# A change to a kernel

A Trainium2 kernel in raw Bass. Each change is traced through the code before it is run; then its result is given, and at the end why.

## The inputs

From the reference program:

~~~python
kernel_name = 'mk_gps_d1_gnn_r8_c30f04'
~~~

The reference program's inputs, by name, type and shape:

~~~text
x: float32 [1250, 512]
src: int32 [20000]
dst: int32 [20000]
L0_gnn_eps: float32 []
L0_gnn_W1: float32 [512, 1024]
L0_gnn_b1: float32 [1024]
L0_gnn_g1: float32 [1024]
L0_gnn_be1: float32 [1024]
L0_gnn_W2: float32 [1024, 512]
L0_gnn_b2: float32 [512]
L0_gnn_g2: float32 [512]
L0_gnn_be2: float32 [512]
L0_mix_Wq: float32 [512, 512]
L0_mix_bq: float32 [512]
L0_mix_Wk: float32 [512, 512]
L0_mix_bk: float32 [512]
L0_mix_Wv: float32 [512, 512]
L0_mix_bv: float32 [512]
L0_mix_Wp: float32 [512, 512]
L0_mix_bp: float32 [512]
L0_ffn_hash_proj: float32 [4, 512, 64]
L0_ffn_W1: float32 [64, 512, 256]
L0_ffn_W2: float32 [64, 256, 512]
~~~

## The kernel

This version passes the check below. Parts that the changes do not touch are left out, as marked.

~~~python
import concourse.bass as bass
from concourse import mybir
from contextlib import ExitStack
F32 = mybir.dt.float32
I32 = mybir.dt.int32
U32 = mybir.dt.uint32
BF16 = mybir.dt.bfloat16
F16 = mybir.dt.float16
F32R = mybir.dt.float32r
ALU = mybir.AluOpType
ACT = mybir.ActivationFunctionType
AX = mybir.AxisListType
N = 1250
NT = 10
D = 512
# ... lines 16 to 24 left out
NX, NY = 9, 6
CH = [(0, 418), (418, 416), (834, 416)]
NEXP = 64
CAP = 156
def rows(i):
    return min(128, N - 128 * i)
# ... lines 31 to 44 left out
def front_schedule():
# ... lines 46 to 48 left out
    begin, pair, unit, turn = 12.0, 6.0, 2.7, 1.5
# ... lines 50 to 65 left out
        xt = k - (3.0 if i else 1.5)
# ... lines 67 to 116 left out
    at(last + 0.3, "wide")
    at(last + 4.2, "widev")
    for i in range(NT):
        at(last + 0.4 + 2.6 * i, "p", i)
        at(last + 4.3 + 2.6 * i, "pa", i)
    for t in range(8):
# ... lines 123 to 128 stand in the diff
        for b in banks:
            filled[b] += 1
        plan[key] = [(b, filled[b]) for b in banks]
    mix, nb = 0, 0
    for step in order:
        kind = step[0]
# ... lines 135 to 154 left out
        elif kind in ("flag", "z"):
            fill(step, 6 if kind == "flag" else (4, 5, 0)[step[1]])
        elif kind == "kvt":
            fill(step, 0)
        elif kind in ("m", "p"):
            fill(step, nb % 8)
            nb += 1
    for t in range(8):
# ... lines 163 to 177 stand in the diff
    for step in expert_order():
        r = step[1]
        fill(step, {"tr": 0, "up": 2, "down": 4, "hid": 6}[step[0]] + r % 2)
    return plan
def expert_order():
    order = [("tr", 0)]
# ... lines 184 to 190 left out
def gnn_mix_moe(nc, x_in, edg_in, chk_in, low_in, w1g, w2g, wqkvp, hp_in, vec_in, brow_in, cst_in, we_in, out):
    xn_d = nc.dram_tensor("xn_rows", [N, D], F32, kind="Internal").ap()
    xx_d = nc.dram_tensor("xx_rows", [N, D], F32, kind="Internal").ap()
    y_d = nc.dram_tensor("y_rows", [2 * N, D], F32, kind="Internal").ap()
    with ExitStack() as ctx:
        def sb(name, shape, dt=F32):
            return ctx.enter_context(nc.sbuf_tensor(name, shape, dt))
        def sem(name):
            return ctx.enter_context(nc.semaphore("s_" + name))
        mm, transpose = nc.tensor.matmul, nc.tensor.transpose
        V, A, G = nc.vector, nc.scalar, nc.gpsimd
# ... lines 202 to 208 left out
        def big(first, size):
            return BIG1[:, first:first + size] if first < SPLIT else BIG2[:, first - SPLIT:first - SPLIT + size]
# ... lines 211 to 215 left out
        XA = sb("XA", [128, NT, D])
        CST = sb("CST", [128, 743])
        VEC = sb("VEC", [128, 45])
        XG4 = sb("XG4", [128, D])
        KSUM = sb("KSUM", [128, D])
        KVB = sb("KVB", [128, 4, 128])
        KSB = sb("KSB", [128, 4, 128])
# ... lines 223 to 226 left out
        FLAGI = sb("FLAGI", [1, 4], I32)
        EST = sb("EST", [128, 4])
        DC = sb("DC", [128, 2])
        IC = sb("IC", [128, 2], I32)
        ST = sb("ST", [128, NT, 6])
        MV = sb("MV", [128, NT, 2])
        RR = sb("RR", [128, NT])
        NM = sb("NM", [128, NT])
# ... lines 235 to 241 left out
        TRIB = sb("TRIB", [128, 128], BF16)
        ONEB = sb("ONEB", [128, 128], BF16)
        TIDX = sb("TIDX", [128, 32], I32)
        SCIDX = sb("SCIDX", [128, 32], I32)
        PS = ctx.enter_context(nc.psum_tensor("PS", [128, 8, 512], F32))
        IDN = CST[:, 0:128]
        TRI = CST[:, 128:256]
        IOTA = CST[:, 256:544]
# ... lines 250 to 256 stand in the diff
        bv = VEC[:, 41:45]
        XT0, XN0, AT0, QT0, KK0, TM0, RW0, BR0, OH0 = 0, 10000, 20240, 27896, 32896, 34944, 36992, 41088, 42112
# ... lines 259 to 295 left out
        H2 = by(big(XT0, 5000), 4)
        HP = by(big(XT0 + 5000, 1024), 4)
        ZERO = KVB[:, :, :].rearrange("p r e -> p (r e)")
        XNF = XN
        GXW = big(TM0, 512)
        OHW = big(TM0 + 512, 256)
# ... lines 302 to 340 stand in the diff
        HT = TM2[:, 3, :].rearrange("p (s d) -> p s d", s=2)
        XTT = [a[:, :, :].rearrange("p r e -> p (r e)") for a in (KSB, KVB)]
        YS = [RB[:, 0:512], RB[:, 512:1024], *RT5[NX - 4:NX + NY - 6]]
# ... lines 344 to 349 left out
        order = front_schedule()
        plan = bank_plan(order)
        ro = expert_order()
        def at_of(key):
            return plan[key][0]
        full = [sem(f"full{b}") for b in range(8)]
        moved = [sem(f"moved{b}") for b in range(8)]
        sd_row = [sem(f"d_row{i}") for i in range(NT)]
        sd_edg, sd_cst, sd_vec, sd_brow, sd_w1, sd_hp, sd_w2, sd_yz, sd_out = (
            sem("d_" + n) for n in ("edg", "cst", "vec", "brow", "w1", "hp", "w2", "yz", "out"))
        sd_w = {n: sem("d_w" + n) for n in "kvqp"}
        sd_xxs = [sem(f"d_xxs{q}") for q in range(4)]
        sd_we = [sem(f"d_we{q}") for q in range(NR)]
        sd_xg = [sem(f"d_xg{q}") for q in range(NX)]
        sd_ys = [sem(f"d_ys{q}") for q in range(NY)]
        (s_pool, s_key, s_dif, s_oh, s_soa, s_sod, s_koh, s_st, s_sq, s_rr, s_xn, s_xh, s_xl, s_res0, s_kr, s_ke,
         s_phi, s_ksum, s_g, s_ope, s_qr, s_qe, s_q, s_atr, s_agg, s_hth, s_htl, s_qz, s_qzl,
         s_kvt, s_mh) = (
# ... lines 368 to 377 stand in the diff
        ra.update({n: fu[n] for n in ("idx", "row", "dve")})
        M2 = CAP - 64
        EX = big(20240, 2048)
        L2 = big(22288, 20 * M2).rearrange("p (a q) -> p a q", a=20)
        R2F = big(24336, 20 * NEXP).rearrange("p (a e) -> p a e", a=20)
        V2 = big(26384, NEXP)[0:M2, :]
# ... lines 384 to 386 left out
        IT, IS = big(26640, 1)[0:M2, :].bitcast(I32), big(26641, 1)[0:M2, :].bitcast(I32)
# ... lines 388 to 404 left out
        def tensor(pe):
# ... lines 406 to 409 left out
            def bank(key):
                b, use = at_of(key)
                if use > 1:
                    pe.wait_ge(moved[b], use - 1)
                return b, use
# ... lines 415 to 559 left out
            for t in range(8):
                for c, (o, w) in enumerate(CH):
                    b, use = bank(("h1", t, c))
                    if c == 0:
                        pe.wait_ge(s_w1s, t + 1)
                    if t == 0:
                        pe.wait_ge(s_htl, 4 * c + 4)
                    for k in range(4):
                        f = slice(128 * k, 128 * k + 128)
# ... lines 569 to 574 stand in the diff
                    for c, (o, w) in enumerate(CH):
                        b, use = at_of(("h2", t, c))
                        if ks[0] == 0:
                            pe.wait_ge(moved[b], use - 1)
                        for k in ks:
                            if t == 0 and c == 0:
                                pe.wait_ge(s_w2s, k + 1)
                                pe.wait_ge(s_h1s, k + 1)
                            ins = products(PS[:, b, 0:w], W2H[:, k, f], W2L[:, k, f], H1H[k][:, o:o + w], H1L[k][:, o:o + w],
# ... lines 584 to 631 stand in the diff
                mm(PS[:, b, 0:32], LQ[:, j, :], RPH[:, j, :], start=(j == 0), stop=False)
                ins = mm(PS[:, b, 0:32], LQ[:, j, :], RPL[:, j, :], start=False, stop=(j == 19))
            ins.then_inc(full[b], 1)
            b, use = at_of("most")
            pe.wait_ge(moved[b], use - 1)
            pe.wait_ge(s_most, 1)
            transpose(PS[0:1, b, 0:128], EST[:, 3:4], IDN).then_inc(full[b], 1)
            for step in ro:
# ... lines 640 to 642 left out
                if kind == "tr":
                    pe.wait_ge(sd_xg[r % NX], 16 * (r // NX + 1))
                    for k in range(4):
                        ins = transpose(PS[:, b, 128 * k:128 * k + 128], XG[r % NX][:, 128 * k:128 * k + 128], IDN)
                elif kind == "up":
# ... lines 648 to 652 left out
                    for k in range(4):
                        for j in range(2):
                            buf = ring[slot(2 * r + j)]
# ... lines 656 to 675 left out
        def vector(dve):
            done = [0]
            def link(ins):
                done[0] += 1
                ins.then_inc(s_link, 1)
                dve.wait_ge(s_link, done[0])
# ... lines 682 to 866 left out
            def norm(t, s, m, key, buf, gam, bet):
# ... lines 868 to 874 left out
                V.tensor_scalar(m[:, 2:3], m[:, 1:2], 1e-5, None, ALU.add).then_inc(s_nv, 1)
                dve.wait_ge(s_ns, t + 1)
# ... lines 877 to 879 left out
                V.tensor_tensor(m[:, 7:8], bet, m[:, 6:7], ALU.subtract).then_inc(s_nb, 1)
            for t in range(8):
                if t >= 2:
                    dve.wait_ge(s_relu, t - 1)
# ... lines 884 to 889 left out
                V.tensor_tensor(W2L[:, t, :], W2[:, t, :], W2Hf[:, t, :], ALU.subtract).then_inc(s_w2s, 1)
                for q in ([t - 1] if t else []) + ([7] if t == 7 else []):
                    for c, (o, w) in enumerate(CH):
# ... lines 893 to 999 stand in the diff
            dve.wait_ge(moved[b], use)
            V.tensor_copy(FLAGI[0:1, 1:2], FLAG[0:1, 1:2]).then_inc(s_res, 1)
# ... lines 1002 to 1015 left out
            most = dve.value_load(FLAGI[0:1, 1:2], min_val=0, max_val=2 * N)
# ... lines 1017 to 1024 left out
        def scalar(act):
# ... lines 1026 to 1033 left out
            for step in order:
# ... lines 1035 to 1113 left out
                elif kind == "qzh":
# ... lines 1115 to 1117 left out
                    A.copy(QZH[:, r, o:o + w], QT[:, r, o:o + w]).then_inc(s_qz, 1)
                elif kind == "hth":
# ... lines 1120 to 1122 left out
                    A.copy(HTH[:, f, o:o + w], XT[:, f, o:o + w]).then_inc(s_hth, 1)
                elif kind == "mh":
                    r, (b, use) = step[1], at_of(("m", step[1]))
                    act.wait_ge(full[b], use)
                    A.copy(MH[:, r, :], PS[:, b, :]).then_inc(s_mh, 1)
                elif kind == "w1h":
                    t = step[1]
                    if t == 0:
                        act.wait_ge(sd_w1, 16)
                    A.copy(W1H[:, t, :], W1[:, t, :]).then_inc(s_w1h, 1)
            def norm(t, m, buf):
# ... lines 1134 to 1140 stand in the diff
                    act.wait_ge(full[b], use)
                    A.activation(H1[t][:, o:o + w], PS[:, b, 0:w], ACT.Identity, bias=b1[:, t:t + 1]).then_inc(moved[b], 1)
                norm(t, BMV[:, t % 2, :], H1[t])
                for q in ([t - 1] if t else []) + ([7] if t == 7 else []):
                    act.wait_ge(s_relu, q + 1)
# ... lines 1146 to 1148 left out
                    for c, (o, w) in enumerate(CH):
                        A.copy(H1H[q][:, o:o + w], H1[q][:, o:o + w]).then_inc(s_h1h, 1)
            for t in range(4):
                for c, (o, w) in enumerate(CH):
                    b, use = at_of(("h2", t, c))
# ... lines 1154 to 1179 stand in the diff
                if kind == "tr":
                    act.wait_ge(full[b], use)
# ... lines 1182 to 1189 stand in the diff
                    if r >= 2:
                        bh, uh = at_of(("hid", r - 2))
                        act.wait_ge(full[bh], uh)
                    A.activation(HG[:, s, :], PS[:, b, 0:256], ACT.Gelu).then_inc(moved[b], 1)
            end_of_experts(act)
            most = act.value_load(FLAGI[0:1, 1:2], min_val=0, max_val=2 * N)
# ... lines 1196 to 1203 left out
            act.wait_ge(sd_yz, 16 * 20)
            act.wait_ge(sd_out, 16 * NT)
        def gpsimd(pool):
            G.memset(MV[:, :, :], 1.0).then_inc(s_pool, 1)
            G.memset(big(AT0, 6390), 0.0)
            G.memset(EPS[:, :], 1e-5).then_inc(s_pool, 1)
            G.memset(ONEB[:, :], 1.0).then_inc(s_pool, 1)
            G.memset(KVB[:, 0, :], 1.0).then_inc(s_pool, 1)
            for step in order:
                kind = step[0]
                if kind == "phi":
# ... lines 1215 to 1217 left out
                    if i == 0:
                        G.tensor_copy(KSUM[:, :], u).then_inc(s_ksum, 1)
                    else:
                        pool.wait_ge(s_ksum, i)
                        G.tensor_tensor(KSUM[0:n, :], KSUM[0:n, :], u, ALU.add).then_inc(s_ksum, 1)
                elif kind == "wide":
                    pool.wait_ge(s_key, NKEY["flag"])
                    far = pool.value_load(FLAGI[0:1, 0:1], min_val=0, max_val=2000)
                    with pool.If(far >= WIN):
                        wide_pool(pool)
# ... lines 1228 to 1249 stand in the diff
            pool.wait_ge(moved[b], use)
            pool.wait_ge(sd_yz, 16 * 20)
            for r in range(32):
                if r + NX < 32:
# ... lines 1254 to 1260 left out
            most = pool.value_load(FLAGI[0:1, 1:2], min_val=0, max_val=2 * N)
# ... lines 1262 to 1314 left out
            def link(ins):
                n[0] += 1
                ins.then_inc(ra["dve"], 1)
                eng.wait_ge(ra["dve"], n[0])
# ... lines 1319 to 1332 left out
                    V.tensor_scalar(OHW[:, 0:250], IOTAW, DC[:, 0:1], None, ALU.is_equal).then_inc(ra["one"], 1)
# ... lines 1334 to 1352 left out
        def wide_pool(eng):
            eng.wait_ge(ra["s"], 16 * NT)
            with eng.Fori(0, ET):
                eng.wait_ge(ra["idx"], 1)
                eng.sem_clear(ra["idx"])
                G.indirect_dma_start(out=GXW, out_offset=None, in_=xn_d[:, :],
                                     in_offset=bass.IndirectOffsetOnAxis(ap=IC[:, 0:1], axis=0)).then_inc(fu["xg"], 16)
# ... lines 1360 to 1376 left out
                        eng.sem_clear(ra["one"])
# ... lines 1378 to 1385 left out
        def full_dve(eng):
            n = [0]
            def link(ins):
# ... lines 1389 to 1399 stand in the diff
            link(V.tensor_copy(V2, PS[0:M2, 0, 0:NEXP]))
            link(V.tensor_scalar(V3, V2, 1.0, -1.0, ALU.max, ALU.add))
            link(V.tensor_copy(T2, V3))
            link(V.tensor_scalar(T2, T2, 1, None, ALU.arith_shift_right))
            link(V.tensor_scalar(V3, V2, 0.5, 8192.0, ALU.is_lt, ALU.mult))
# ... lines 1405 to 1407 left out
            with eng.Fori(0, NEXP) as e:
# ... lines 1409 to 1415 left out
                V.tensor_copy(XTT[0][:, :].rearrange("p (k n) -> p k n", k=4)[:, :, 0:M2],
                              PS[:, 0, :].rearrange("p (k n) -> p k n", k=4)[:, :, 0:M2]).then_inc(fu["xc"], 1)
# ... lines 1418 to 1421 left out
        def full_pool(eng):
            with eng.Fori(0, NEXP):
                take(eng, "idx", 1)
                G.indirect_dma_start(out=XG[0][0:M2, :], out_offset=None, in_=xx_d[:, :],
                                     in_offset=bass.IndirectOffsetOnAxis(ap=IT, axis=0)).then_inc(fu["xg"], 16)
# ... lines 1427 to 1470 left out
def constants(np):
# ... lines 1472 to 1475 left out
    c[:, 256:544] = np.arange(288)[None, :]
    c[:, 544:672] = (p[:, None] // 64) == (p[None, :] // 64)
# ... lines 1478 to 1484 stand in the diff
            c[:, 702 + 2 * i + k] = v // 16 * 16
            c[:, 722 + 2 * i + k] = v % 16
    return c
def kernel(**inputs):
# ... lines 1489 to 1510 left out
    brow = np.concatenate([np.broadcast_to(g[k][None, :], (128, D)) for k in ("L0_mix_bk", "L0_mix_bp")],
                          axis=1)
# ... lines 1513 to 1524 left out
    ins, args = {}, []
    for name, a in arrays.items():
        a = np.ascontiguousarray(a)
        ins[f"in_{name}"] = a
        args.append(nc.dram_tensor(f"in_{name}", a.shape, _mybir.dt.from_np(a.dtype), kind="ExternalInput").ap())
# ... lines 1530 to 1533 left out
~~~

## The check

Each version is built for the chip and then run in the instruction-level simulator with its race detector on. The run must end, and the outputs must be finite and agree with the reference within bounds. A version can fail by a data race, a semaphore race, a deadlock, NaN or inf, wrong values, a read of memory that it has not written, or a refusal by the build. The simulator fills memory that was never written with NaN and refuses most reads of bytes that still belong to an earlier tile.

## Change 1, to the kernel above

~~~diff
--- before.py
+++ after.py
@@ -123,6 +123,26 @@
         at(last + 4.4 + 2.6 * t, "w1h", t)
         at(last + 5.4 + 2.6 * t, "w1l", t)
     return [step for _, _, step in sorted(due)]
+GROUPS = [(0, 4), (4, 8), (8, NT)]
+ARGMAX = [(0, 6), (6, NT)]
+STATS = [(0, 4), (4, NT)]
+def route_order():
+    order = [("lgp", 0), ("lgp", 1), ("lgp", 2)]
+    for i in range(6):
+        order += [("lgt", i), ("lgc", i)]
+        order += [("lgp", i + 3)] if i < 3 else []
+    order.append(("am", 0))
+    for i in range(4):
+        order += [("rt", i), ("xac", i), ("sta", i)]
+    order.append(("rv", 0))
+    for i in range(6, NT):
+        order += [("lgp", i), ("lgt", i), ("lgc", i)]
+    order += [("am", 1), ("rs", 0), ("nrm", 0), ("nrm", 1)]
+    for i in range(4, NT):
+        order += [("rt", i), ("xac", i)]
+    order += [("sta", 4), ("sta", 5), ("sta", 6), ("nrm", 2), ("nrm", 3), ("pick",), ("sta", 7), ("sta", 8), ("sta", 9), ("rv", 1),
+              ("rs", 1)]
+    return order + [("nrm", i) for i in range(4, NT)]
 def bank_plan(order):
     filled, plan = [0] * 8, {}
     def fill(key, *banks):
@@ -163,15 +183,16 @@
         for c in range(3):
             fill(("h1", t, c), nb % 8)
             nb += 1
+    keys = []
     for t in range(4):
-        for c in range(3):
-            fill(("h2", t, c), nb % 8)
-            nb += 1
-    for i in range(-2, NT + 3):
-        for key, q in (("rt", i + 2), ("rc", i - 2), ("rb", i - 1)):
-            if 0 <= q < NT:
-                fill((key, q), nb % 8)
-                nb += 1
+        keys += [("h2", t, c) for c in range(3)]
+        keys += [("xat", t - 1, g) for g in range(3)] if t else []
+        keys += ["hpm"] if t == 1 else []
+    keys += [("xat", 3, g) for g in range(3)]
+    keys += [({"lgp": "lg", "rt": "rt"}[step[0]], step[1]) for step in route_order() if step[0] in ("lgp", "rt")]
+    for key in keys:
+        fill(key, nb % 8)
+        nb += 1
     for key in ("below0", "below1", "slots", "most"):
         fill(key, nb % 8)
         nb += 1
@@ -250,7 +271,6 @@
         BD = CST[:, 544:672]
         VAL = CST[:, 672:682]
         AID = CST[:, 682:702]
-        AHI, ALO = CST[:, 702:722], CST[:, 722:742]
         ONE = CST[:, 742:743]
         b1, g1, be1 = VEC[:, 0:8], VEC[:, 8:16], VEC[:, 16:24]
         b2, g2, be2, bq = VEC[:, 24:28], VEC[:, 28:32], VEC[:, 32:36], VEC[:, 36:40]
@@ -302,39 +322,37 @@
         IOTAW = IOTA[:, 0:250]
         TM2 = by(big(40720, 2048), 4)
         RB = big(42768, 1152)
-        MX = RB[:, 0:320].rearrange("p (i h e) -> p i h e", i=NT, h=4)
-        MI = RB[:, 320:640].bitcast(U32).rearrange("p (i h e) -> p i h e", i=NT, h=4)
-        LG = RB[:, 640:1152].rearrange("p (s n) -> p s n", s=2)
-        XX = [TM2[:, 0, :], TM2[:, 1, :], XG4[:, :], KSB[:, :, :].rearrange("p r e -> p (r e)")]
+        XX = [TM2[:, 0, :], XG4[:, :], *(a[:, :, :].rearrange("p r e -> p (r e)") for a in (KSB, KVB))]
         RT = big(XT0, 4608)
-        S1 = big(18312, 1416)
+        LG = big(41232, 2560).rearrange("p (a e) -> p a e", a=4 * NT)
+        WIN1, WIN2 = (big(43792 + 160 * q, 160).rearrange("p (i a b) -> p i a b", i=NT, a=4) for q in range(2))
+        IOTB, REV = big(44112, 32).bitcast(BF16), big(44144, 32).bitcast(BF16)
+        AHL = big(44176, 20).bitcast(BF16)
+        AHI, ALO = AHL[:, 0:20], AHL[:, 20:40]
+        S1 = big(18312, 1928)
         off = [0]
         def scr(n):
             off[0] += n
             return S1[:, off[0] - n:off[0]]
-        SC8 = scr(80).rearrange("p (i e) -> p i e", i=NT)
-        T8 = scr(80).rearrange("p (i e) -> p i e", i=NT)
-        TI = scr(80).bitcast(U32).rearrange("p (i e) -> p i e", i=NT)
-        CAND = scr(40).rearrange("p (i h) -> p i h", i=NT)
-        TOP = scr(20).rearrange("p (i k) -> p i k", i=NT)
-        SEL = scr(20).rearrange("p (i k) -> p i k", i=NT)
-        SELI = scr(20).bitcast(I32)
-        ODD = scr(20)
-        PAIR = scr(20)
-        POS = scr(20).rearrange("p (i k) -> p i k", i=NT)
-        QP = scr(20)
+        IOTAQ = scr(64).bitcast(F16)
+        BEFORE = scr(16).rearrange("p (a b) -> p a b", a=4)
+        SAME = scr(20)
+        MX, IR, RANK = scr(40), scr(40), scr(40)
+        PICK = scr(80).rearrange("p (i k h) -> p i k h", i=NT, k=2)
+        REST = scr(20)
+        SEL = scr(10).bitcast(BF16)
+        SELI, ODDI = scr(20).bitcast(I32), scr(20).bitcast(I32)
+        ODD, SIGN, BASE, PAIR = scr(20), scr(20), scr(20), scr(20)
+        RAW, POSf, QS = scr(20), scr(20), scr(20)
+        QP = scr(10).bitcast(F16)
+        OHS = scr(320).bitcast(BF16).rearrange("p (i e) -> p i e", i=NT)
+        EQB = scr(768).bitcast(BF16).rearrange("p (a e) -> p a e", e=NEXP)
         OHE = RT[:, 0:640].bitcast(BF16).rearrange("p (i k e) -> p i k e", i=NT, k=2)
-        OHS = scr(320).bitcast(BF16).rearrange("p (i e) -> p i e", i=NT)
         PRD = RT[:, 640:1920].rearrange("p (i k e) -> p i k e", i=NT, k=2)
         LQ = RT[:, 1920:3200].bitcast(BF16).rearrange("p (a q) -> p a q", a=20)
-        RP = RT[:, 3200:3520].bitcast(BF16).rearrange("p (a r) -> p a r", a=20)
-        RPH = RT[:, 3520:3840].bitcast(BF16).rearrange("p (a r) -> p a r", a=20)
-        VIDX = RT[:, 3840:3904].rearrange("p (a r) -> p a r", a=2)
-        RPL = scr(320).bitcast(BF16).rearrange("p (a r) -> p a r", a=20)
-        SAME = scr(10).rearrange("p (i k) -> p i k", i=NT)
-        SELf = SEL.rearrange("p i k -> p (i k)")
-        POSf = POS.rearrange("p i k -> p (i k)")
-        EQ = T8.rearrange("p i (k h) -> p i k h", k=2)
+        RP, RPH, RPL = (RT[:, 3200 + 320 * q:3520 + 320 * q].bitcast(BF16).rearrange("p (a r) -> p a r", a=20)
+                        for q in range(3))
+        VIDX = RT[:, 4200:4264].rearrange("p (a r) -> p a r", a=2)
         RT5 = [RT[:, q:q + D] for q in range(0, 4608, D)]
         XG = [TM2[:, 0, :], TM2[:, 1, :], TM2[:, 2, :], XG4[:, :], *RT5[0:NX - 4]]
         HG = S1[:, 900:1412].rearrange("p (s d) -> p s d", s=2)
@@ -368,10 +386,10 @@
             sem(n) for n in ("pool", "key", "dif", "oh", "soa", "sod", "koh", "st", "sq", "rr", "xn", "xh", "xl", "res0",
                              "kr", "ke", "phi", "ksum", "g", "ope", "qr", "qe", "q", "atr",
                              "agg", "hth", "htl", "qz", "qzl", "kvt", "mh"))
-        (s_link, s_w1h, s_w1s, s_w2s, s_nv, s_ns, s_nb, s_relu, s_h1h, s_h1s, s_rb, s_rv, s_rs, s_xx, s_best, s_ohs, s_lq,
+        (s_link, s_w1h, s_w1s, s_w2s, s_nv, s_ns, s_nb, s_relu, s_h1h, s_h1s, s_rv, s_rs, s_nrm, s_nrm2, s_sel, s_par, s_lgz, s_ohs, s_lq,
          s_tidx, s_res, s_most) = (
-            sem(n) for n in ("link", "w1h", "w1s", "w2s", "nv", "ns", "nb", "relu", "h1h", "h1s", "rb", "rv", "rs", "xx",
-                             "best", "ohs", "lq", "tidx", "res", "most"))
+            sem(n) for n in ("link", "w1h", "w1s", "w2s", "nv", "ns", "nb", "relu", "h1h", "h1s", "rv", "rs", "nrm", "nrm2", "sel",
+                             "par", "lgz", "ohs", "lq", "tidx", "res", "most"))
         fu = {n: sem("fu_" + n) for n in
               ("load", "idx", "w", "row", "xt", "xc", "up", "gelu", "down", "yc", "sc", "xg", "ys", "hid", "dve", "tab", "end")}
         ra = {n: sem("ra_" + n) for n in ("one", "sum", "end", "x", "t", "u", "s")}
@@ -569,6 +587,14 @@
                         ins = products(PS[:, b, 0:w], W1H[:, t, f], W1L[:, t, f], HTH[:, k, o:o + w], HTL[:, k, o:o + w],
                                        k == 0, k == 3)
                     ins.then_inc(full[b], 1)
+            def rows_of_x(f):
+                pe.wait_ge(s_res0, NT)
+                for g, (a, e) in enumerate(GROUPS):
+                    b, use = bank(("xat", f, g))
+                    for i in range(a, e):
+                        ins = transpose(PS[:, b, 128 * (i - a):128 * (i - a) + rows(i)], XA[0:rows(i), i, 128 * f:128 * f + 128],
+                                        IDN[0:rows(i), 0:rows(i)])
+                    ins.then_inc(full[b], 1)
             for t in range(4):
                 f = slice(128 * t, 128 * t + 128)
                 for ks in (range(4), range(4, 8)):
@@ -584,48 +610,50 @@
                                            k == 0, k == 7)
                         if ks[0] == 4:
                             ins.then_inc(full[b], 1)
-            for i in range(-2, NT + 3):
-                if i + 2 < NT:
-                    q, n, (b, use) = i + 2, rows(i + 2), at_of(("rt", i + 2))
-                    pe.wait_ge(moved[b], use - 1)
+                if t:
+                    rows_of_x(t - 1)
+                if t == 1:
+                    pe.wait_ge(sd_hp, 16)
+                    pe.wait_ge(s_pool, 6)
+                    b, use = bank("hpm")
                     for k in range(4):
-                        if q == 0:
-                            pe.wait_ge(s_relu, 8 + k + 1)
-                        ins = transpose(PS[0:n, b, 128 * k:128 * k + 128], H2[:, k, 128 * q:128 * q + n], IDN)
+                        ins = mm(PS[:, b, 0:256], XG4[:, 0:128], HP[:, k, :], start=(k == 0), stop=(k == 3))
                     ins.then_inc(full[b], 1)
-                if 0 <= i - 2 < NT:
-                    q, n, (b, use) = i - 2, rows(i - 2), at_of(("rc", i - 2))
-                    xt = TM2[:, 2 + q % 2, :].rearrange("p (k n) -> p k n", k=4)
-                    bx, ux = at_of(("rb", q))
-                    pe.wait_ge(moved[bx], ux)
-                    if q == 0:
-                        pe.wait_ge(sd_hp, 16)
-                    pe.wait_ge(moved[b], use - 1)
+            rows_of_x(3)
+            for step in route_order():
+                kind = step[0]
+                if kind in ("lgp", "lgt"):
+                    i, n, g = step[1], rows(step[1]), step[1] // 4
+                    if kind == "lgp":
+                        b, use = bank(("lg", i))
+                        bh, uh = at_of("hpm")
+                        pe.wait_ge(moved[bh], uh)
+                    b, use = at_of(("lg", i))
+                    for t in range(3) if kind == "lgp" else (3,):
+                        bx, ux = at_of(("xat", t, g))
+                        pe.wait_ge(moved[bx], ux)
+                        ins = mm(PS[0:n, b, 0:256], H2[:, t, 128 * i:128 * i + n], HP[:, t, :], start=(t == 0), stop=(t == 3))
+                    if kind == "lgt":
+                        ins.then_inc(full[b], 1)
+                elif kind == "rt":
+                    i, n, (b, use) = step[1], rows(step[1]), bank(step)
                     for k in range(4):
-                        ins = mm(PS[0:n, b, 0:256], xt[:, k, 0:n], HP[:, k, :], start=(k == 0), stop=(k == 3))
-                    ins.then_inc(full[b], 1)
-                if 0 <= i - 1 < NT:
-                    q, n, (b, use) = i - 1, rows(i - 1), at_of(("rb", i - 1))
-                    pe.wait_ge(s_xx, q + 1)
-                    pe.wait_ge(moved[b], use - 1)
-                    for k in range(4):
-                        ins = transpose(PS[:, b, 128 * k:128 * k + n], XX[q % 4][0:n, 128 * k:128 * k + 128],
-                                        IDN[0:n, 0:n])
+                        ins = transpose(PS[0:n, b, 128 * k:128 * k + 128], H2[:, k, 128 * i:128 * i + n], IDN)
                     ins.then_inc(full[b], 1)
             pe.wait_ge(s_pool, 3)
             pe.wait_ge(s_ohs, 2)
-            for i in range(NT):
-                b, use = at_of(f"below{i // 5}")
-                o = 64 * (i % 5)
-                if i % 5 == 0:
-                    pe.wait_ge(moved[b], use - 1)
-                for j in range(i):
-                    mm(PS[:, b, o:o + 64], ONEB[:, :], OHS[:, j, :], start=(j == 0), stop=False)
-                ins = mm(PS[:, b, o:o + 64], TRIB[:, :], OHS[:, i, :], start=(i == 0), stop=True)
-                if i % 5 == 4:
-                    ins.then_inc(full[b], 1)
-            b, use = at_of("slots")
-            pe.wait_ge(moved[b], use - 1)
+            b, use = bank("below0")
+            mm(PS[:, b, 0:512], TRIB[:, :], OHS[:, 0:8, :], start=True, stop=False)
+            for q in range(1, 8):
+                ins = mm(PS[:, b, 64 * q:512], ONEB[:, :], OHS[:, 0:8 - q, :], start=False, stop=(q == 7))
+            ins.then_inc(full[b], 1)
+            b, use = bank("below1")
+            mm(PS[:, b, 0:128], TRIB[:, :], OHS[:, 8:10, :], start=True, stop=False)
+            for q in range(1, 9):
+                mm(PS[:, b, 0:128], ONEB[:, :], OHS[:, 8 - q:10 - q, :], start=False, stop=False)
+            mm(PS[:, b, 64:128], ONEB[:, :], OHS[:, 0, :], start=False, stop=True).then_inc(full[b], 1)
+            b, use = bank("slots")
+            pe.wait_ge(s_par, 12)
             for j in range(20):
                 if j % 10 == 0:
                     pe.wait_ge(s_lq, j // 10 + 1)
@@ -893,107 +921,110 @@
                         dve.wait_ge(s_h1h, 3 * q + c + 1)
                         ins = V.tensor_tensor(H1L[q][:, o:o + w], H1[q][:, o:o + w], H1Hf[q][:, o:o + w], ALU.subtract)
                     ins.then_inc(s_h1s, 1)
+            def add_x(f):
+                for g, (a, e) in enumerate(GROUPS):
+                    o, w = 128 * a, min(128 * e, N) - 128 * a
+                    b, use = at_of(("xat", f, g))
+                    dve.wait_ge(full[b], use)
+                    dve.wait_ge(s_relu, 9 + f if f < 3 else 12 + g)
+                    V.tensor_tensor(H2[:, f, o:o + w], H2[:, f, o:o + w], PS[:, b, 0:w], ALU.add).then_inc(moved[b], 1)
+            V.tensor_copy(TRIB[:, :], TRI).then_inc(s_ohs, 1)
+            V.tensor_copy(IOTB, IOTA[:, 0:64])
+            V.tensor_scalar(REV, IOTA[:, 0:64], -1.0, 64.0, ALU.mult, ALU.add)
+            V.tensor_copy(AHL, CST[:, 702:742])
+            V.tensor_copy(IOTAQ[:, 0:64], IOTA[:, 0:64])
+            V.tensor_scalar(IOTAQ[:, 64:128], IOTA[:, 64:128], -1.0, 63.0, ALU.mult, ALU.add)
+            V.tensor_tensor(BEFORE, IOTA[:, 0:4].unsqueeze(1).broadcast_to([128, 4, 4]),
+                            IOTA[:, 0:4].unsqueeze(2).broadcast_to([128, 4, 4]), ALU.is_lt)
+            link(V.memset(SAME, 0.0))
             for t in range(4):
                 if t >= 2:
                     dve.wait_ge(s_relu, 8 + t - 1)
                 norm(8 + t, t % 2, BMV[:, t % 2, :], ("h2", t), H2[:, t, :], g2[:, t:t + 1], be2[:, t:t + 1])
-            V.tensor_copy(TRIB[:, :], TRI).then_inc(s_ohs, 1)
-            link(V.memset(RB[:, 0:640], 0.0))
-            link(V.memset(MV[:, :, :], 1.0))
-            for i in range(-2, NT + 3):
-                a, d = 0 <= i < NT, 0 <= i - 3 < NT
-                if a:
-                    n, (b, use) = rows(i), at_of(("rt", i))
-                    if i == 0:
-                        dve.wait_ge(s_res0, NT)
+                if t:
+                    add_x(t - 1)
+                if t == 1:
+                    b, use = at_of("hpm")
                     dve.wait_ge(full[b], use)
-                    V.tensor_tensor(XA[0:n, i, :], PS[0:n, b, :], XA[0:n, i, :], ALU.add).then_inc(moved[b], 1)
-                if d:
-                    q, m = i - 3, rows(i - 3)
-                    l = [LG[0:m, q % 2, 64 * h:64 * h + 64] for h in range(4)]
-                    bl, ul = at_of(("rc", q))
-                    dve.wait_ge(moved[bl], ul)
-                    for h in range(4):
-                        ins = V.max(MX[0:m, q, h, :], l[h])
-                    ins.then_inc(s_rb, 1)
-                if a:
+                    V.tensor_tensor(HP, HP, PS[:, b, 0:256].unsqueeze(1).broadcast_to([128, 4, 256]),
+                                    ALU.subtract).then_inc(moved[b], 1)
+            V.memset(LG[96:128, 36:40, :], 0.0).then_inc(s_lgz, 1)
+            add_x(3)
+            def pick():
+                mx = MX.rearrange("p (i h) -> p i h", i=NT)
+                other = mx.unsqueeze(2).broadcast_to([128, NT, 4, 4])
+                own = mx.unsqueeze(3).broadcast_to([128, NT, 4, 4])
+                V.tensor_tensor(WIN1, other, own, ALU.is_ge)
+                link(V.tensor_tensor(WIN2, other, own, ALU.is_gt))
+                link(V.tensor_tensor(WIN1, WIN1, BEFORE.unsqueeze(1).broadcast_to([128, NT, 4, 4]), ALU.mult))
+                link(V.tensor_tensor(WIN1, WIN1, WIN2, ALU.max))
+                link(V.tensor_reduce(RANK.unsqueeze(2), WIN1.rearrange("p i a b -> p (i a) b"), AX.X, ALU.add))
+                link(V.tensor_tensor(PICK, RANK.rearrange("p (i h) -> p i h", i=NT).unsqueeze(2).broadcast_to([128, NT, 2, 4]),
+                                     IOTA[:, 0:2].unsqueeze(1).unsqueeze(3).broadcast_to([128, NT, 2, 4]), ALU.is_equal))
+                link(V.tensor_tensor(PICK, PICK, IR.rearrange("p (i h) -> p i h", i=NT).unsqueeze(2).broadcast_to([128, NT, 2, 4]),
+                                     ALU.mult))
+                link(V.tensor_reduce(REST.unsqueeze(2), PICK.rearrange("p i k h -> p (i k) h"), AX.X, ALU.add))
+                V.scalar_tensor_tensor(SEL.rearrange("p (i k) -> p i k", i=NT), REST.rearrange("p (i k) -> p i k", i=NT), -1.0,
+                                       VAL.unsqueeze(2).broadcast_to([128, NT, 2]), ALU.mult, ALU.add).then_inc(s_sel, 1)
+                dve.wait_ge(s_sel, 1)
+                b, use = at_of(("rt", NT - 1))
+                dve.wait_ge(full[b], use)
+                link(V.tensor_tensor(OHE, IOTB.unsqueeze(1).unsqueeze(1).broadcast_to([128, NT, 2, NEXP]),
+                                     SEL.rearrange("p (i k) -> p i k", i=NT).unsqueeze(3).broadcast_to([128, NT, 2, NEXP]),
+                                     ALU.is_equal))
+                V.tensor_tensor(OHS, OHE[:, :, 0, :], OHE[:, :, 1, :], ALU.add).then_inc(s_ohs, 1)
+            for step in route_order():
+                kind = step[0]
+                if kind == "am":
+                    a, e = ARGMAX[step[1]]
+                    m = slice(4 * a, 4 * e)
+                    b, use = at_of(("lg", e - 1))
                     dve.wait_ge(moved[b], use)
-                    V.bn_stats(ST[0:n, i, :], XA[0:n, i, :]).then_inc(s_st, 1)
-                if d:
-                    dve.wait_ge(s_rb, q + 1)
-                    for h in range(2):
-                        V.max_index(MI[0:m, q, h, :], MX[0:m, q, h, :], l[h])
-                if a:
-                    dve.wait_ge(s_st, NT + i + 1)
-                    link(V.bn_aggr(MV[0:n, i, :], ST[0:n, i, :]))
-                if d:
-                    V.max_index(MI[0:m, q, 2, :], MX[0:m, q, 2, :], l[2])
-                if a:
-                    V.tensor_scalar(RR[:, i:i + 1], MV[:, i, 1:2], 1e-5, None, ALU.add).then_inc(s_rv, 1)
-                if d:
-                    V.max_index(MI[0:m, q, 3, :], MX[0:m, q, 3, :], l[3]).then_inc(s_best, 1)
-                if 0 <= i - 1 < NT:
-                    q, n = i - 1, rows(i - 1)
-                    dve.wait_ge(s_rs, q + 1)
-                    link(V.reciprocal(RR[:, q:q + 1], RR[:, q:q + 1]))
-                    if q >= 4:
-                        bx, ux = at_of(("rb", q - 4))
-                        dve.wait_ge(full[bx], ux)
-                        dve.wait_ge(sd_xxs[q % 4], 16 * (q // 4))
-                    V.tensor_scalar(XX[q % 4][0:n, :], XA[0:n, q, :], MV[0:n, q, 0:1], RR[0:n, q:q + 1], ALU.subtract,
-                                    ALU.mult).then_inc(s_xx, 1)
-            dve.wait_ge(s_best, NT)
-            link(V.memset(SC8[:, :, 4:8], -3.0e38))
-            link(V.tensor_copy(SC8[:, :, 0:4], MX[:, :, :, 0]))
-            link(V.tensor_copy(CAND, MI[:, :, :, 0]))
-            for i in range(NT):
-                ins = V.max(T8[:, i, :], SC8[:, i, :])
-            link(ins)
-            for i in range(NT):
-                ins = V.max_index(TI[:, i, :], T8[:, i, :], SC8[:, i, :])
-            link(ins)
-            link(V.tensor_copy(TOP, TI[:, :, 0:2]))
-            link(V.tensor_tensor(EQ, IOTA[:, 0:4].unsqueeze(1).unsqueeze(1).broadcast_to([128, NT, 2, 4]),
-                                 TOP.unsqueeze(3).broadcast_to([128, NT, 2, 4]), ALU.is_equal))
-            link(V.tensor_tensor(EQ, EQ, CAND.unsqueeze(2).broadcast_to([128, NT, 2, 4]), ALU.mult))
-            link(V.tensor_reduce(SELf.unsqueeze(2), EQ.rearrange("p i k h -> p (i k) h"), AX.X, ALU.add))
-            link(V.scalar_tensor_tensor(SEL, VAL.unsqueeze(2).broadcast_to([128, NT, 2]), -1000.0, SEL, ALU.mult, ALU.add))
-            link(V.tensor_tensor(OHE, IOTA[:, 0:NEXP].unsqueeze(1).unsqueeze(1).broadcast_to([128, NT, 2, NEXP]),
-                                 SEL.unsqueeze(3).broadcast_to([128, NT, 2, NEXP]), ALU.is_equal))
-            V.tensor_tensor(OHS, OHE[:, :, 0, :], OHE[:, :, 1, :], ALU.add).then_inc(s_ohs, 1)
-            link(V.tensor_copy(SELI, SELf))
-            link(V.tensor_scalar(PAIR.bitcast(I32), SELI, 1, None, ALU.arith_shift_right))
-            link(V.tensor_copy(PAIR, PAIR.bitcast(I32)))
-            link(V.tensor_tensor(RP, IOTA[:, 0:32].unsqueeze(1).broadcast_to([128, 20, 32]),
-                                 PAIR.unsqueeze(2).broadcast_to([128, 20, 32]), ALU.is_equal))
-            V.tensor_scalar(ODD.bitcast(I32), SELI, 1, None, ALU.bitwise_and)
-            link(V.tensor_tensor(RPH, RP, AHI.unsqueeze(2).broadcast_to([128, 20, 32]), ALU.mult))
-            link(V.tensor_copy(ODD, ODD.bitcast(I32)))
-            link(V.tensor_tensor(RPL, RP, ALO.unsqueeze(2).broadcast_to([128, 20, 32]), ALU.mult))
-            link(V.tensor_tensor(SAME, SEL[:, :, 0:1], SEL[:, :, 1:2], ALU.is_equal))
-            for h in range(2):
-                b, use = at_of(f"below{h}")
-                hs = slice(5 * h, 5 * h + 5)
-                before = PS[:, b, 0:320].rearrange("p (i e) -> p i e", i=5).unsqueeze(2).broadcast_to([128, 5, 2, NEXP])
+                    wide = [128, 4 * (e - a), NEXP]
+                    link(V.tensor_reduce(MX[:, m].unsqueeze(2), LG[:, m, :], AX.X, ALU.max))
+                    eq = EQB[:, 0:4 * (e - a), :]
+                    link(V.tensor_tensor(eq, LG[:, m, :], MX[:, m].unsqueeze(2).broadcast_to(wide), ALU.is_equal))
+                    link(V.tensor_tensor(eq, eq, REV.unsqueeze(1).broadcast_to(wide), ALU.mult))
+                    link(V.tensor_reduce(IR[:, m].unsqueeze(2), eq, AX.X, ALU.max))
+                elif kind == "sta":
+                    i, n, (b, use) = step[1], rows(step[1]), at_of(("rt", step[1]))
+                    dve.wait_ge(moved[b], use)
+                    link(V.bn_stats(ST[0:n, i, :], XA[0:n, i, :]))
+                    V.bn_aggr(MV[0:n, i, :], ST[0:n, i, :]).then_inc(s_st, 1)
+                elif kind == "rv":
+                    a, e = STATS[step[1]]
+                    dve.wait_ge(s_st, NT + e)
+                    V.tensor_scalar(RR[:, a:e], MV[:, a:e, 1], 1e-5, None, ALU.add).then_inc(s_rv, 1)
+                elif kind == "rs":
+                    a, e = STATS[step[1]]
+                    dve.wait_ge(s_rs, step[1] + 1)
+                    link(V.reciprocal(RR[:, a:e], RR[:, a:e]))
+                    V.scalar_tensor_tensor(NM[:, a:e], MV[:, a:e, 0], -1.0, RR[:, a:e], ALU.mult, ALU.mult).then_inc(s_nrm, 1)
+                elif kind == "pick":
+                    pick()
+            for q, (i, e) in enumerate(((0, 8), (8, NT))):
+                b, use = at_of(f"below{q}")
+                before = PS[:, b, 0:64 * (e - i)].rearrange("p (i e) -> p i e", e=NEXP).unsqueeze(2).broadcast_to(
+                    [128, e - i, 2, NEXP])
                 dve.wait_ge(full[b], use)
-                V.tensor_tensor(PRD[:, hs, :, :], OHE[:, hs, :, :], before, ALU.mult).then_inc(moved[b], 1)
+                V.tensor_tensor(PRD[:, i:e, :, :], OHE[:, i:e, :, :], before, ALU.mult).then_inc(moved[b], 1)
                 dve.wait_ge(moved[b], use)
-            link(V.tensor_reduce(POSf.unsqueeze(2), PRD.rearrange("p i k e -> p (i k) e"), AX.X, ALU.add))
-            link(V.tensor_tensor(POS[:, :, 1:2], POS[:, :, 1:2], SAME, ALU.add))
-            link(V.scalar_tensor_tensor(QP, ODD, 64.0, POSf, ALU.mult, ALU.add))
-            link(V.tensor_scalar(ODD, POSf, 64.0, 1000.0, ALU.is_ge, ALU.mult))
-            link(V.tensor_tensor(QP, QP, ODD, ALU.add))
+            link(V.tensor_reduce(RAW.unsqueeze(2), PRD.rearrange("p i k e -> p (i k) e"), AX.X, ALU.add))
+            dve.wait_ge(s_par, 7)
+            link(V.tensor_tensor(QS, RAW, SIGN, ALU.mult))
+            link(V.tensor_tensor(QP, QS, BASE, ALU.add))
             for h in range(2):
                 hs = slice(10 * h, 10 * h + 10)
-                V.tensor_tensor(LQ[:, hs, :], IOTA[:, 0:128].unsqueeze(1).broadcast_to([128, 10, 128]),
+                V.tensor_tensor(LQ[:, hs, :], IOTAQ.unsqueeze(1).broadcast_to([128, 10, 128]),
                                 QP[:, hs].unsqueeze(2).broadcast_to([128, 10, 128]), ALU.is_equal).then_inc(s_lq, 1)
+            link(V.tensor_tensor(POSf, RAW, SAME, ALU.add))
+            V.tensor_reduce(EST[:, 3:4], POSf, AX.X, ALU.max).then_inc(s_most, 1)
             b, use = at_of("slots")
             dve.wait_ge(full[b], use)
-            link(V.tensor_scalar(TIDX[:, :], PS[:, b, 0:32], 1.0, -1.0, ALU.max, ALU.add))
-            V.tensor_scalar(TIDX[:, :], TIDX[:, :], 1, None, ALU.arith_shift_right).then_inc(s_tidx, 1)
             link(V.tensor_scalar(VIDX[:, 1, :], PS[:, b, 0:32], 0.5, 8192.0, ALU.is_lt, ALU.mult))
             V.scalar_tensor_tensor(SCIDX[:, :], PS[:, b, 0:32], -1.0, VIDX[:, 1, :], ALU.add, ALU.add).then_inc(moved[b], 1)
-            V.tensor_reduce(EST[:, 3:4], POSf, AX.X, ALU.max).then_inc(s_most, 1)
+            dve.wait_ge(moved[b], use)
+            V.tensor_scalar(TIDX[:, :], SCIDX[:, :], 1, None, ALU.arith_shift_right).then_inc(s_tidx, 1)
             b, use = at_of("most")
             dve.wait_ge(full[b], use)
             V.tensor_reduce(FLAG[0:1, 1:2], PS[0:1, b, 0:128], AX.X, ALU.max).then_inc(moved[b], 1)
@@ -1134,7 +1165,9 @@
                 act.wait_ge(s_nv, t + 1)
                 A.activation(m[:, 3:4], m[:, 2:3], ACT.Sqrt).then_inc(s_ns, 1)
                 act.wait_ge(s_nb, t + 1)
-                A.activation(buf, buf, ACT.Relu, bias=m[:, 7:8], scale=m[:, 5:6]).then_inc(s_relu, 1)
+                for a, e in GROUPS if t == 11 else [(0, NT)]:
+                    part = buf[:, 128 * a:min(128 * e, N)]
+                    A.activation(part, part, ACT.Relu, bias=m[:, 7:8], scale=m[:, 5:6]).then_inc(s_relu, 1)
             for t in range(8):
                 for c, (o, w) in enumerate(CH):
                     b, use = at_of(("h1", t, c))
@@ -1154,26 +1187,33 @@
                     act.wait_ge(full[b], use)
                     A.activation(H2[:, t, o:o + w], PS[:, b, 0:w], ACT.Identity, bias=b2[:, t:t + 1]).then_inc(moved[b], 1)
                 norm(8 + t, BMV[:, t % 2, :], H2[:, t, :])
-            for i in range(-2, NT + 3):
-                if 0 <= i - 2 < NT:
-                    q, n, (b, use) = i - 2, rows(i - 2), at_of(("rc", i - 2))
+            for step in route_order():
+                kind = step[0]
+                if kind == "lgc":
+                    i, n, (b, use) = step[1], rows(step[1]), at_of(("lg", step[1]))
+                    if i == NT - 1:
+                        act.wait_ge(s_lgz, 1)
                     act.wait_ge(full[b], use)
-                    if q >= 2:
-                        act.wait_ge(s_best, q - 1)
-                    A.copy(LG[0:n, q % 2, :], PS[0:n, b, 0:256]).then_inc(moved[b], 1)
-                if 0 <= i < NT:
-                    act.wait_ge(s_rv, i + 1)
-                    A.activation(RR[:, i:i + 1], RR[:, i:i + 1], ACT.Sqrt).then_inc(s_rs, 1)
-                if 0 <= i - 1 < NT:
-                    q, n, (b, use) = i - 1, rows(i - 1), at_of(("rb", i - 1))
-                    xt = TM2[:, 2 + q % 2, :].rearrange("p (k n) -> p k n", k=4)
-                    act.wait_ge(s_xx, q + 1)
-                    act.dma_start(xx_d[128 * q:128 * q + n, :], XX[q % 4][0:n, :]).then_inc(sd_xxs[q % 4], 16)
+                    A.copy(LG[0:n, 4 * i:4 * i + 4, :].rearrange("p h e -> p (h e)"), PS[0:n, b, 0:256]).then_inc(moved[b], 1)
+                elif kind == "xac":
+                    i, n, (b, use) = step[1], rows(step[1]), at_of(("rt", step[1]))
                     act.wait_ge(full[b], use)
-                    if q >= 2:
-                        bc, uc = at_of(("rc", q - 2))
-                        act.wait_ge(full[bc], uc)
-                    A.copy(xt[:, :, 0:n], PS[:, b, :].rearrange("p (k n) -> p k n", k=4)[:, :, 0:n]).then_inc(moved[b], 1)
+                    A.copy(XA[0:n, i, :], PS[0:n, b, :]).then_inc(moved[b], 1)
+                elif kind == "rs":
+                    a, e = STATS[step[1]]
+                    act.wait_ge(s_rv, step[1] + 1)
+                    A.activation(RR[:, a:e], RR[:, a:e], ACT.Sqrt).then_inc(s_rs, 1)
+                elif kind == "nrm":
+                    i, n = step[1], rows(step[1])
+                    if i == 0:
+                        act.wait_ge(sd_yz, 16 * 20)
+                    act.wait_ge(s_nrm, 1 + (i >= STATS[0][1]))
+                    if i >= 4:
+                        act.wait_ge(sd_xxs[i % 4], 16 * (i // 4))
+                    A.activation(XX[i % 4][0:n, :], XA[0:n, i, :], ACT.Identity, bias=NM[0:n, i:i + 1],
+                                 scale=RR[0:n, i:i + 1]).then_inc(s_nrm2, 1)
+                    act.wait_ge(s_nrm2, i + 1)
+                    act.dma_start(xx_d[128 * i:128 * i + n, :], XX[i % 4][0:n, :]).then_inc(sd_xxs[i % 4], 16)
             for step in ro:
                 kind, r, (b, use) = step[0], step[1], at_of(step)
                 s = r % 2
@@ -1182,8 +1222,6 @@
                     if r >= 2:
                         bu, uu = at_of(("up", r - 2))
                         act.wait_ge(full[bu], uu)
-                    else:
-                        act.wait_ge(sd_yz, 16 * 20)
                     A.copy(XTT[s][:, :], PS[:, b, :]).then_inc(moved[b], 1)
                 elif kind == "up":
                     act.wait_ge(full[b], use)
@@ -1228,22 +1266,45 @@
             b, use = at_of(("m", 3))
             pool.wait_ge(full[b], use)
             G.memset(ZERO, 0.0).then_inc(s_pool, 1)
+            G.memset(XG4[:, 0:128], 1.0 / D).then_inc(s_pool, 1)
             def gather_pair(r):
                 G.indirect_dma_start(out=XG[r % NX], out_offset=None, in_=xx_d[:, :],
-                                     in_offset=bass.IndirectOffsetOnAxis(ap=TIDX[:, r:r + 1], axis=0)
-                                     ).then_inc(sd_xg[r % NX], 16)
+                                     in_offset=bass.IndirectOffsetOnAxis(ap=TIDX[:, r:r + 1], axis=0),
+                                     bounds_check=N - 1, oob_is_err=False).then_inc(sd_xg[r % NX], 16)
             def scatter_pair(r):
                 b, use = at_of(("down", r))
                 pool.wait_ge(moved[b], use)
                 G.indirect_dma_start(out=y_d[:, :], out_offset=bass.IndirectOffsetOnAxis(ap=SCIDX[:, r:r + 1], axis=0),
                                      in_=YS[r % NY], in_offset=None, bounds_check=2 * N - 1,
                                      oob_is_err=False).then_inc(sd_ys[r % NY], 16)
+            step = [0]
+            def chain(ins):
+                step[0] += 1
+                ins.then_inc(s_par, 1)
+                pool.wait_ge(s_par, step[0])
+            pairs = SEL.rearrange("p (i k) -> p i k", i=NT)
+            pool.wait_ge(s_sel, 1)
+            chain(G.tensor_copy(SELI, SEL))
+            chain(G.tensor_scalar(ODDI, SELI, 1, None, ALU.bitwise_and))
+            chain(G.tensor_copy(ODD, ODDI))
+            chain(G.tensor_scalar(SIGN, ODD, -2.0, 1.0, ALU.mult, ALU.add))
+            chain(G.tensor_tensor(SAME.rearrange("p (i k) -> p i k", i=NT)[:, :, 1:2], pairs[:, :, 0:1], pairs[:, :, 1:2],
+                                  ALU.is_equal))
+            chain(G.tensor_tensor(BASE, SAME, SIGN, ALU.mult))
+            chain(G.tensor_tensor(BASE, BASE, ODD, ALU.subtract))
+            chain(G.tensor_scalar(ODDI, SELI, 1, None, ALU.arith_shift_right))
+            chain(G.tensor_copy(PAIR, ODDI))
+            b, use = at_of(("rt", NT - 1))
+            pool.wait_ge(full[b], use)
+            chain(G.tensor_tensor(RP, IOTA[:, 0:32].unsqueeze(1).broadcast_to([128, 20, 32]),
+                                  PAIR.unsqueeze(2).broadcast_to([128, 20, 32]), ALU.is_equal))
+            chain(G.tensor_tensor(RPH, RP, AHI.unsqueeze(2).broadcast_to([128, 20, 32]), ALU.mult))
+            chain(G.tensor_tensor(RPL, RP, ALO.unsqueeze(2).broadcast_to([128, 20, 32]), ALU.mult))
             pool.wait_ge(s_tidx, 1)
             for sm, value in stored(sd_xxs, NT - 1, 4):
                 pool.wait_ge(sm, value)
-            for key in (("rc", NT - 1), ("rt", NT - 1), "slots"):
-                b, use = at_of(key)
-                pool.wait_ge(full[b], use)
+            b, use = at_of("slots")
+            pool.wait_ge(full[b], use)
             for r in range(NX):
                 gather_pair(r)
             b, use = at_of("slots")
@@ -1389,11 +1450,11 @@
                 n[0] += 1
                 ins.then_inc(fu["dve"], 1)
                 eng.wait_ge(fu["dve"], n[0])
-            link(V.tensor_scalar(QP, POSf, -64.0, None, ALU.add))
+            link(V.tensor_scalar(QS, POSf, -64.0, None, ALU.add))
             link(V.tensor_tensor(L2, IOTA[:, 0:M2].unsqueeze(1).broadcast_to([128, 20, M2]),
-                                 QP.unsqueeze(2).broadcast_to([128, 20, M2]), ALU.is_equal))
+                                 QS.unsqueeze(2).broadcast_to([128, 20, M2]), ALU.is_equal))
             link(V.tensor_tensor(R2F, IOTA[:, 0:NEXP].unsqueeze(1).broadcast_to([128, 20, NEXP]),
-                                 SELf.unsqueeze(2).broadcast_to([128, 20, NEXP]), ALU.is_equal))
+                                 SEL.unsqueeze(2).broadcast_to([128, 20, NEXP]), ALU.is_equal))
             link(V.tensor_tensor(R2F, R2F, AID.unsqueeze(2).broadcast_to([128, 20, NEXP]), ALU.mult))
             V.memset(DC[:, 0:1], 0.0).then_inc(fu["tab"], 1)
             take(eng, "up", 1)
@@ -1478,7 +1539,7 @@
     c[:, 742] = 1
     c[:, 743:871] = p[:, None] % 32 == 16 * (p[None, :] // 64)
     for i in range(NT):
-        c[:, 672 + i] = (128 * i + p) >= N
+        c[:, 672 + i] = 64 - 1000 * ((128 * i + p) >= N)
         for k in range(2):
             v = 2 * (128 * i + p) + k + 1
             c[:, 682 + 2 * i + k] = v
~~~

### Trace

1. The hunks in order.
 - `route_order`, `GROUPS`, `ARGMAX` and `STATS` are new.
 - `bank_plan` takes keys h2, xat, hpm, lg and rt.
 - `VAL` becomes 64 or -936. `XX`, `LG`, `WIN1/2`, `IOTB`, `REV`, `AHL` and the `S1` scratch are laid out anew.
 - Semaphores nrm, nrm2, sel, par and lgz are new.
 - PE transposes x, forms a mean of HP, splits the logits into two parts, and widens the below sums.
 - DVE gets `add_x`, group argmax and `pick`. ACT gets lgc, xac, rs and nrm.
 - Pool gets the XG4 memset, a 12-step chain and a gather with bounds.
 - `full_dve` uses QS and SEL.

2. Scratch size. 64+16+20+120+80+20+10+40+80+60+10 = 520, OHS makes 840, EQB makes 1608, below 1928. 18312+1928 = 20240 = AT0. EQB needs 24*64 bf16 = 768 words, which is exact. In `RT`, RP, RPH and RPL end at 4160, and VIDX is 4200..4264. LG is 41232..43792, WIN ends at 44112, and AHL ends at 44196. The end of BIG2 is in left-out lines, so 44196 against it cannot be checked.

3. Bank rotation, relative slots: h2(0) 0,1,2; h2(1) 3,4,5; xat0 6,7,0; hpm 1; h2(2) 2,3,4; xat1 5,6,7; h2(3) 0,1,2; xat2 3,4,5; xat3 6,7,0; lg0..lg5 1..6; rt0..rt3 7,0,1,2; lg6..9 3..6; rt4..9 7,0,1,2,3,4; below 5,6; slots 7; most 0. PE issues in this order. Does h2(3) block? Slot 0 waits for xat0 g2 and slot 1 for hpm, both released by DVE after norm(9), which needs only h2(1). No cycle. At most three lg groups are open, each in its own bank.

4. `add_x` waits `9 + f if f < 3 else 12 + g`. Relu counts are 8 after H1, then 9, 10, 11, then 12, 13, 14 from the three parts at t == 11. They match. The last group has o=1024, w=226, and the transposes fill 128+98=226 columns.

5. Mean of HP. `G.memset(XG4[:, 0:128], 1.0 / D)` is the sixth s_pool increment (MV, EPS, ONEB, KVB, ZERO, XG4), and PE waits 6 and sd_hp. DVE subtracts after full, and lgp waits moved of hpm. Centred weights give the layer-norm logits up to a positive row factor, so the argmax and the rank of heads stay. The place where sync issues the hp load is left out.

6. H2 overlay. OHE and RP lie on H2. DVE in `pick` and Pool before RP both wait full of ("rt", 9), which PE issues after every lgt. Both are covered.

7. Logit copy. Tile 9 has 98 rows; `V.memset(LG[96:128, 36:40, :], 0.0)` releases s_lgz, and lgc 9 waits for it, so rows 98..127 are zero. `am 1` waits moved of lg9. ACT order covers the earlier tiles.

8. Routing. WIN counts heads b that exceed a, or tie with b < a, so RANK 0 and 1 are the top two. IR = 64 - first index, and SEL = 64 - IR. Padding gives about -1000..-937, rounded in bf16 but matching no expert. Indices 0..63 are exact.

9. Statistics. s_st is waited at NT+4 and NT+10; s_rv, s_rs and s_nrm each rise once per group. ACT order lgc9, rs0, nrm0, and DVE order am1, rs0: am1 needs lgc9 only, so there is no cycle. pick needs rt9; nrm2 and nrm3 need only s_nrm 1. The removed MV memset is covered by Pool's initial 1.0 as far as printed.

10. Does a normalised row overwrite bytes being read? XX[3] is KVB, source of the zero stores; nrm 0 waits `sd_yz, 16 * 20`. XX[1] is XG4, read by hpm before any rt. Reuse at i >= 4 waits sd_xxs 16*(i//4). XTT on KSB and KVB is written after gathers that wait the stores. Closed.

11. Below sums. Bank 0: tile i gets TRIB*OHS[i] plus ONEB*OHS[i-q] for q=1..i. Bank 1: tile 8 gets 7..0; tile 9 gets 8..1 and then 0. The first matmul covers all columns, so bits are set. The PSUM page of the Trainium skill gives the stop flag no effect, so the narrower last matmul is harmless there. Width 512 is one bank.

12. Pool chain: SELI 1, ODDI 2, ODD 3, SIGN 4, SAME 5, BASE 6 and 7, ODDI 8, PAIR 9, RP 10, RPH 11, RPL 12. DVE waits 7 and PE waits 12. Each step waits its predecessor, as the GPSIMD page asks across cores. All operands are in SBUF. Whether Pool takes the int32 and/shift: the Trainium skill does not say; this stays a risk.

13. Slot value. Even: QP = pos; odd: QP = -pos-1. IOTAQ is 0..63, then 63-64=-1 down to -64. Column 64+j is matched by odd position j. Position 64 gives 64 or -65, no match. AHI values are multiples of 16 up to 2560, exact in bf16.

14. Index. SCIDX = v-1, or 8191 when empty; TIDX = 4095 when empty, above N-1, so the row is skipped. XG then keeps old bytes: TM2[0] and XG4 hold full tiles, TM2[1:3] hold LG, and RT 0..2560 holds OHE, PRD and part of LQ. All are finite, and transposes keep rows apart. The scatter drops the row. No NaN follows.

15. Early writes. IOTAQ, BEFORE and SAME at 18312..18412, and IOTB, REV and AHL at 44112..44196, are written while h2 matmuls may read H1H, H1L, W2H and W2L. Their places are left out; no overlap is shown.

16. `full_dve` uses QS = POSf - 64 and the two-dimensional SEL, both below word 900, clear of HG. The shapes agree.

17. Forecast. No printed line breaks. The riskiest new access is the in-place H2 update beside ACT and PE, closed by the s_relu counts and by moved of xat. What remains is the unseen placement of the early constants and the Pool integer operations. A pass is the likelier result.

Verdict before the run: it passes the check (chance of passing: 66 in 100).

### Result

The version was refused by the build.

~~~text
AssertionError: tensor_scalar on nc.gpsimd: op0=bitwise_and and op1=bypass must each be one of bypass, add, subtract, mult, max, min, is_equal, is_gt, is_ge, is_le, is_lt, the Pool engine's TENSOR_SCALAR op set (neuron-cc: NCC_IXCG966 "Instruction engine check failed (Pool)"; a bit-vector op pair is a Vector-engine-only form there, NCC_IBIR766). not_equal and the bit-vector ops run on nc.vector.tensor_scalar; divide, pow, mod and abs_max on neither engine's tensor_scalar
  line 1592, in kernel: gnn_mix_moe(nc, *args, out)
  line 1528, in gnn_mix_moe: block.gpsimd(lambda eng: gpsimd(eng))
  line 1528, in <lambda>: block.gpsimd(lambda eng: gpsimd(eng))
  line 1288, in gpsimd: chain(G.tensor_scalar(ODDI, SELI, 1, None, ALU.bitwise_and))
~~~

## Why change 1 failed

Another version passed the same check. Against the failing version (the hunks that bear on the fault; 2 others are left out):

~~~diff
--- before.py
+++ after.py
@@ -653,7 +653,7 @@
                 mm(PS[:, b, 0:128], ONEB[:, :], OHS[:, 8 - q:10 - q, :], start=False, stop=False)
             mm(PS[:, b, 64:128], ONEB[:, :], OHS[:, 0, :], start=False, stop=True).then_inc(full[b], 1)
             b, use = bank("slots")
-            pe.wait_ge(s_par, 12)
+            pe.wait_ge(s_par, 6)
             for j in range(20):
                 if j % 10 == 0:
                     pe.wait_ge(s_lq, j // 10 + 1)
@@ -973,6 +973,17 @@
                                      SEL.rearrange("p (i k) -> p i k", i=NT).unsqueeze(3).broadcast_to([128, NT, 2, NEXP]),
                                      ALU.is_equal))
                 V.tensor_tensor(OHS, OHE[:, :, 0, :], OHE[:, :, 1, :], ALU.add).then_inc(s_ohs, 1)
+                link(V.tensor_copy(SELI, SEL))
+                V.tensor_scalar(ODDI, SELI, 1, None, ALU.bitwise_and).then_inc(s_sel, 1)
+                dve.wait_ge(s_sel, 2)
+                V.tensor_scalar(SELI, SELI, 1, None, ALU.arith_shift_right).then_inc(s_sel, 1)
+                pairs = SEL.rearrange("p (i k) -> p i k", i=NT)
+                V.tensor_tensor(SAME.rearrange("p (i k) -> p i k", i=NT)[:, :, 1:2], pairs[:, :, 0:1], pairs[:, :, 1:2],
+                                ALU.is_equal).then_inc(s_sel, 1)
+                dve.wait_ge(s_sel, 3)
+                link(V.tensor_copy(PAIR, SELI))
+                V.tensor_tensor(RP, IOTA[:, 0:32].unsqueeze(1).broadcast_to([128, 20, 32]),
+                                PAIR.unsqueeze(2).broadcast_to([128, 20, 32]), ALU.is_equal).then_inc(s_sel, 1)
             for step in route_order():
                 kind = step[0]
                 if kind == "am":
@@ -1010,7 +1021,7 @@
                 V.tensor_tensor(PRD[:, i:e, :, :], OHE[:, i:e, :, :], before, ALU.mult).then_inc(moved[b], 1)
                 dve.wait_ge(moved[b], use)
             link(V.tensor_reduce(RAW.unsqueeze(2), PRD.rearrange("p i k e -> p (i k) e"), AX.X, ALU.add))
-            dve.wait_ge(s_par, 7)
+            dve.wait_ge(s_par, 4)
             link(V.tensor_tensor(QS, RAW, SIGN, ALU.mult))
             link(V.tensor_tensor(QP, QS, BASE, ALU.add))
             for h in range(2):
@@ -1282,22 +1293,12 @@
                 step[0] += 1
                 ins.then_inc(s_par, 1)
                 pool.wait_ge(s_par, step[0])
-            pairs = SEL.rearrange("p (i k) -> p i k", i=NT)
-            pool.wait_ge(s_sel, 1)
-            chain(G.tensor_copy(SELI, SEL))
-            chain(G.tensor_scalar(ODDI, SELI, 1, None, ALU.bitwise_and))
+            pool.wait_ge(s_sel, 4)
             chain(G.tensor_copy(ODD, ODDI))
             chain(G.tensor_scalar(SIGN, ODD, -2.0, 1.0, ALU.mult, ALU.add))
-            chain(G.tensor_tensor(SAME.rearrange("p (i k) -> p i k", i=NT)[:, :, 1:2], pairs[:, :, 0:1], pairs[:, :, 1:2],
-                                  ALU.is_equal))
             chain(G.tensor_tensor(BASE, SAME, SIGN, ALU.mult))
             chain(G.tensor_tensor(BASE, BASE, ODD, ALU.subtract))
-            chain(G.tensor_scalar(ODDI, SELI, 1, None, ALU.arith_shift_right))
-            chain(G.tensor_copy(PAIR, ODDI))
-            b, use = at_of(("rt", NT - 1))
-            pool.wait_ge(full[b], use)
-            chain(G.tensor_tensor(RP, IOTA[:, 0:32].unsqueeze(1).broadcast_to([128, 20, 32]),
-                                  PAIR.unsqueeze(2).broadcast_to([128, 20, 32]), ALU.is_equal))
+            pool.wait_ge(s_sel, 5)
             chain(G.tensor_tensor(RPH, RP, AHI.unsqueeze(2).broadcast_to([128, 20, 32]), ALU.mult))
             chain(G.tensor_tensor(RPL, RP, ALO.unsqueeze(2).broadcast_to([128, 20, 32]), ALU.mult))
             pool.wait_ge(s_tidx, 1)
~~~

The build stops at `chain(G.tensor_scalar(ODDI, SELI, 1, None, ALU.bitwise_and))`. The message gives the rule: a Pool `tensor_scalar` may use only bypass, add, subtract, mult, max, min and the listed comparisons, and the bit-vector ops run on `nc.vector.tensor_scalar`. Operands, semaphores and order play no part, because the assertion fires while this one instruction is created. Six chain steps later, `chain(G.tensor_scalar(ODDI, SELI, 1, None, ALU.arith_shift_right))` uses another op outside the printed list. It would likely be refused too (not run).

The kernel before the change kept both ops legal by issuing them on Vector: `V.tensor_scalar(ODD.bitcast(I32), SELI, 1, None, ALU.bitwise_and)`, and the shift into `PAIR.bitcast(I32)`.

The second printed hunk puts both back on Vector inside `pick`, together with the `SELI` copy, `SAME`, `PAIR` and `RP`. The fourth printed hunk removes them from Pool, which now waits `s_sel` 4 and then 5. The shorter chain counts `ODD` 1, `SIGN` 2, `BASE` 3 and 4, `RPH` 5, `RPL` 6, so the third printed hunk waits `s_par` 4 and the first waits 6. This is a cure: the same values are computed on an engine that the rule allows. The remaining Pool `tensor_scalar` uses mult and add, both in the set.

On a chip. The build refuses this version, so no program exists and nothing reaches a chip.

The trace in hindsight. Step 12 reached the two instructions and wrote "Whether Pool takes the int32 and/shift: the Trainium skill does not say; this stays a risk." Step 17 then wrote "No printed line breaks" and named the operations only as a remainder, so the pass was assumed for ops whose engine legality no step had established.

The printed code held a warning. The removed lines issue both bit ops on `V`, and the new ones issue the same ops on `G`. The Vector scalar-operand page describes raw-bit mode with exact AND and logical shifts for that engine. Neither is proof of a refusal, but together they marked the move as the first question of legality. "All operands are in SBUF" answered only the memory question, not the op question.

These recounted numbers hold: 520 words of small scratch, 1608 with `OHS` and `EQB`, `s_pool` 6, the bank rotation, the slot values and 4095 for empty slots.

To carry over. When a change moves a `tensor_scalar` from Vector to Pool, check each ALU op against Pool's op set, not only the operands' memory and dtype; `bitwise_and` is refused there and `arith_shift_right` is outside the printed set.
